# Slot offsets of the second batch's token chunks in the software-pipelined tail block

A Trainium2 kernel in raw Bass, reviewed for correctness before it was run.

## The reference

~~~python
import numpy as np
import jax
import jax.numpy as jnp
def _softmax(x, axis=-1):
    return jax.nn.softmax(x, axis=axis)
def _gelu(x):
    return jax.nn.gelu(x, approximate=True)
def _silu(x):
    return jax.nn.silu(x)
def _sigmoid(x):
    return jax.nn.sigmoid(x)
def _layernorm(x, axis=-1, eps=1e-05):
    m = jnp.mean(x, axis=axis, keepdims=True)
    v = jnp.var(x, axis=axis, keepdims=True)
    return (x - m) / jnp.sqrt(v + eps)
def _scatter_add(tgt, idx, src, axis=0):
    return tgt.at[idx].add(src)
def _segment_sum(src, seg, n):
    return jax.ops.segment_sum(src, seg, n)
kernel_name = 'mk_seq_preln_d2_jaxref_r8_4a1d2a'
def setup_inputs(seed: int=0):
    np.random.seed(seed)
    _w = jnp.asarray
    def _L0_attn_setup():
        import math
        import jax, jax.numpy as jnp
        import numpy as np
        NUM_HEADS = 16
        NUM_BUCKETS = 32
        def _relative_position_bucket(relative_position):
            num_buckets = NUM_BUCKETS
            n = jnp.maximum(-relative_position, 0)
            max_exact = num_buckets // 2
            is_small = n < max_exact
            n_safe = jnp.maximum(n, 1).astype(jnp.float32)
            val_if_large = max_exact + (jnp.log(n_safe / max_exact) / math.log(num_buckets / max_exact) * (num_buckets - max_exact)).astype(jnp.int32)
            val_if_large = jnp.minimum(val_if_large, num_buckets - 1)
            return jnp.where(is_small, n, val_if_large)
        key = jax.random.key(seed)
        ks = jax.random.split(key, 8)
        B, S, D = (2, 256, 128)
        s = 1.0 / math.sqrt(D)
        return {'hidden_states': jax.random.normal(ks[0], (B, S, D), jnp.float32), 'Wq': jax.random.normal(ks[1], (D, D), jnp.float32) * s, 'bq': jnp.zeros((D,), jnp.float32), 'Wk': jax.random.normal(ks[2], (D, D), jnp.float32) * s, 'bk': jnp.zeros((D,), jnp.float32), 'Wv': jax.random.normal(ks[3], (D, D), jnp.float32) * s, 'bv': jnp.zeros((D,), jnp.float32), 'rel_bias': jax.random.normal(ks[4], (NUM_BUCKETS, NUM_HEADS), jnp.float32) * 0.02}
    _L0_attn_in = _L0_attn_setup()
    def _L0_ffn_setup():
        import jax, jax.numpy as jnp
        import numpy as np
        DIM = 128
        def _reference_tuple_inner(x, W_r, W_k, W_v, mu_r, mu_k):
            B, T, C = x.shape
            x_prev = jnp.concatenate([jnp.zeros((B, 1, C), x.dtype), x[:, :-1, :]], axis=1)
            xr = mu_r * x + (1.0 - mu_r) * x_prev
            xk = mu_k * x + (1.0 - mu_k) * x_prev
            r = jax.nn.sigmoid(jnp.einsum('btc,dc->btd', xr, W_r))
            k = jnp.einsum('btc,dc->btd', xk, W_k)
            k_act = jnp.square(jax.nn.relu(k))
            out = r * jnp.einsum('btc,dc->btd', k_act, W_v)
            new_state = x[:, -1, :]
            return (out, new_state)
        key = jax.random.key(seed)
        ks = jax.random.split(key, 6)
        B, T, C = (8, 256, DIM)
        x = jax.random.normal(ks[0], (B, T, C), dtype=jnp.float32)
        s = 1.0 / np.sqrt(C)
        W_r = jax.random.uniform(ks[1], (C, C), jnp.float32, -s, s)
        W_k = jax.random.uniform(ks[2], (C, C), jnp.float32, -s, s)
        W_v = jax.random.uniform(ks[3], (C, C), jnp.float32, -s, s)
        mu_r = jax.random.uniform(ks[4], (C,), jnp.float32)
        mu_k = jax.random.uniform(ks[5], (C,), jnp.float32)
        return {'x': x, 'W_r': W_r, 'W_k': W_k, 'W_v': W_v, 'mu_r': mu_r, 'mu_k': mu_k}
    _L0_ffn_in = _L0_ffn_setup()
    def _L1_attn_setup():
        import jax, jax.numpy as jnp
        import numpy as np
        L, B, D, FF = (512, 4, 128, 512)
        EPS = 1e-05
        def layer_norm(x, w, b):
            mu = jnp.mean(x, axis=-1, keepdims=True)
            var = jnp.var(x, axis=-1, keepdims=True)
            return (x - mu) * jax.lax.rsqrt(var + EPS) * w + b
        def spiral_conv(h, lmlg, theta, last_conv_init):
            seq_len = h.shape[0]
            gamma = jnp.exp(-jnp.exp(lmlg))
            c = gamma * jnp.exp(1j * theta.astype(jnp.complex64))
            n = jnp.arange(seq_len)[:, None]
            filt = jnp.power(c[None, :], n)
            filt_fft = jnp.fft.fft(filt, n=2 * seq_len, axis=0)
            x_fft = jnp.fft.fft(h.astype(jnp.complex64), n=2 * seq_len, axis=0)
            conv = jnp.fft.ifft(filt_fft[:, None, :] * x_fft, axis=0)[:seq_len]
            last_conv = jax.lax.stop_gradient(jnp.broadcast_to(last_conv_init[None, :], (h.shape[1], h.shape[2]))).astype(jnp.complex64)
            conv_with_past = conv + last_conv[None, :, :] * filt[:, None, :] * c[None, None, :]
            return conv_with_past.real * h
        key = jax.random.key(seed)
        ks = jax.random.split(key, 10)
        return {'x': jax.random.normal(ks[0], (L, B, D), dtype=jnp.float32), 'lmlg': jax.random.normal(ks[1], (D,), dtype=jnp.float32), 'theta': jax.random.normal(ks[2], (D,), dtype=jnp.float32), 'last_conv_init': jax.random.normal(ks[3], (D,), dtype=jnp.float32), 'ln_w': jax.random.normal(ks[4], (D,), dtype=jnp.float32) * 0.1 + 1.0, 'ln_b': jax.random.normal(ks[5], (D,), dtype=jnp.float32) * 0.1, 'w1': jax.random.normal(ks[6], (D, FF), dtype=jnp.float32) / np.sqrt(D), 'b1': jax.random.normal(ks[7], (FF,), dtype=jnp.float32) * 0.02, 'w2': jax.random.normal(ks[8], (FF, D), dtype=jnp.float32) / np.sqrt(FF), 'b2': jax.random.normal(ks[9], (D,), dtype=jnp.float32) * 0.02}
    _L1_attn_in = _L1_attn_setup()
    def _L1_ffn_setup():
        import jax, jax.numpy as jnp
        import numpy as np
        DIM = 128
        HIDDEN = 352
        NUM_EXPERTS = 8
        TOP_K = 2
        BATCH, SEQ = (4, 256)
        key = jax.random.key(seed)
        ks = jax.random.split(key, 5)
        x = jax.random.normal(ks[0], (BATCH, SEQ, DIM), dtype=jnp.float32)
        gate_w = jax.random.normal(ks[1], (NUM_EXPERTS, DIM), dtype=jnp.float32) * 0.02
        w1 = jax.random.normal(ks[2], (NUM_EXPERTS, HIDDEN, DIM), dtype=jnp.float32) * 0.02
        w3 = jax.random.normal(ks[3], (NUM_EXPERTS, HIDDEN, DIM), dtype=jnp.float32) * 0.02
        w2 = jax.random.normal(ks[4], (NUM_EXPERTS, DIM, HIDDEN), dtype=jnp.float32) * 0.02
        return {'x': x, 'gate_w': gate_w, 'w1': w1, 'w3': w3, 'w2': w2}
    _L1_ffn_in = _L1_ffn_setup()
    _d = {'L0_attn_hidden_states': _L0_attn_in['hidden_states'], 'L0_attn_Wq': _L0_attn_in['Wq'], 'L0_attn_bq': _L0_attn_in['bq'], 'L0_attn_Wk': _L0_attn_in['Wk'], 'L0_attn_bk': _L0_attn_in['bk'], 'L0_attn_Wv': _L0_attn_in['Wv'], 'L0_attn_bv': _L0_attn_in['bv'], 'L0_attn_rel_bias': _L0_attn_in['rel_bias'], 'L0_ffn_W_r': _L0_ffn_in['W_r'], 'L0_ffn_W_k': _L0_ffn_in['W_k'], 'L0_ffn_W_v': _L0_ffn_in['W_v'], 'L0_ffn_mu_r': _L0_ffn_in['mu_r'], 'L0_ffn_mu_k': _L0_ffn_in['mu_k'], 'L1_attn_lmlg': _L1_attn_in['lmlg'], 'L1_attn_theta': _L1_attn_in['theta'], 'L1_attn_last_conv_init': _L1_attn_in['last_conv_init'], 'L1_attn_ln_w': _L1_attn_in['ln_w'], 'L1_attn_ln_b': _L1_attn_in['ln_b'], 'L1_attn_w1': _L1_attn_in['w1'], 'L1_attn_b1': _L1_attn_in['b1'], 'L1_attn_w2': _L1_attn_in['w2'], 'L1_attn_b2': _L1_attn_in['b2'], 'L1_ffn_gate_w': _L1_ffn_in['gate_w'], 'L1_ffn_w1': _L1_ffn_in['w1'], 'L1_ffn_w3': _L1_ffn_in['w3'], 'L1_ffn_w2': _L1_ffn_in['w2']}
    _x0 = _d['L0_attn_hidden_states']
    _d['L0_attn_hidden_states'] = jax.random.normal(jax.random.fold_in(jax.random.key(seed), 1), (2, 1024, 128), dtype=_x0.dtype)
    del _x0
    return _d
def reference(L0_attn_hidden_states, L0_attn_Wq, L0_attn_bq, L0_attn_Wk, L0_attn_bk, L0_attn_Wv, L0_attn_bv, L0_attn_rel_bias, L0_ffn_W_r, L0_ffn_W_k, L0_ffn_W_v, L0_ffn_mu_r, L0_ffn_mu_k, L1_attn_lmlg, L1_attn_theta, L1_attn_last_conv_init, L1_attn_ln_w, L1_attn_ln_b, L1_attn_w1, L1_attn_b1, L1_attn_w2, L1_attn_b2, L1_ffn_gate_w, L1_ffn_w1, L1_ffn_w3, L1_ffn_w2):
    def _L0_attn_ref(hidden_states, Wq, bq, Wk, bk, Wv, bv, rel_bias):
        import math
        import jax, jax.numpy as jnp
        import numpy as np
        NUM_HEADS = 16
        NUM_BUCKETS = 32
        def _relative_position_bucket(relative_position):
            num_buckets = NUM_BUCKETS
            n = jnp.maximum(-relative_position, 0)
            max_exact = num_buckets // 2
            is_small = n < max_exact
            n_safe = jnp.maximum(n, 1).astype(jnp.float32)
            val_if_large = max_exact + (jnp.log(n_safe / max_exact) / math.log(num_buckets / max_exact) * (num_buckets - max_exact)).astype(jnp.int32)
            val_if_large = jnp.minimum(val_if_large, num_buckets - 1)
            return jnp.where(is_small, n, val_if_large)
        B, S, D = hidden_states.shape
        H = NUM_HEADS
        dh = D // H
        q = (hidden_states @ Wq + bq).reshape(B, S, H, dh)
        k = (hidden_states @ Wk + bk).reshape(B, S, H, dh)
        v = (hidden_states @ Wv + bv).reshape(B, S, H, dh)
        scores = jnp.einsum('bqhd,bkhd->bhqk', q, k) / math.sqrt(dh)
        ctx_pos = jnp.arange(S)[:, None]
        mem_pos = jnp.arange(S)[None, :]
        buckets = _relative_position_bucket(mem_pos - ctx_pos)
        bias = rel_bias[buckets]
        bias = jnp.transpose(bias, (2, 0, 1))
        scores = scores + bias[None]
        attn = jax.nn.softmax(scores, axis=-1)
        context = jnp.einsum('bhqk,bkhd->bqhd', attn, v).reshape(B, S, D)
        return context
    def _L0_ffn_ref(x, W_r, W_k, W_v, mu_r, mu_k):
        import jax, jax.numpy as jnp
        import numpy as np
        DIM = 128
        def _reference_tuple_inner(x, W_r, W_k, W_v, mu_r, mu_k):
            B, T, C = x.shape
            x_prev = jnp.concatenate([jnp.zeros((B, 1, C), x.dtype), x[:, :-1, :]], axis=1)
            xr = mu_r * x + (1.0 - mu_r) * x_prev
            xk = mu_k * x + (1.0 - mu_k) * x_prev
            r = jax.nn.sigmoid(jnp.einsum('btc,dc->btd', xr, W_r))
            k = jnp.einsum('btc,dc->btd', xk, W_k)
            k_act = jnp.square(jax.nn.relu(k))
            out = r * jnp.einsum('btc,dc->btd', k_act, W_v)
            new_state = x[:, -1, :]
            return (out, new_state)
        return _reference_tuple_inner(x, W_r, W_k, W_v, mu_r, mu_k)[0]
    def _L1_attn_ref(x, lmlg, theta, last_conv_init, ln_w, ln_b, w1, b1, w2, b2):
        import jax, jax.numpy as jnp
        import numpy as np
        L, B, D, FF = (512, 4, 128, 512)
        EPS = 1e-05
        def layer_norm(x, w, b):
            mu = jnp.mean(x, axis=-1, keepdims=True)
            var = jnp.var(x, axis=-1, keepdims=True)
            return (x - mu) * jax.lax.rsqrt(var + EPS) * w + b
        def spiral_conv(h, lmlg, theta, last_conv_init):
            seq_len = h.shape[0]
            gamma = jnp.exp(-jnp.exp(lmlg))
            c = gamma * jnp.exp(1j * theta.astype(jnp.complex64))
            n = jnp.arange(seq_len)[:, None]
            filt = jnp.power(c[None, :], n)
            filt_fft = jnp.fft.fft(filt, n=2 * seq_len, axis=0)
            x_fft = jnp.fft.fft(h.astype(jnp.complex64), n=2 * seq_len, axis=0)
            conv = jnp.fft.ifft(filt_fft[:, None, :] * x_fft, axis=0)[:seq_len]
            last_conv = jax.lax.stop_gradient(jnp.broadcast_to(last_conv_init[None, :], (h.shape[1], h.shape[2]))).astype(jnp.complex64)
            conv_with_past = conv + last_conv[None, :, :] * filt[:, None, :] * c[None, None, :]
            return conv_with_past.real * h
        h = layer_norm(x, ln_w, ln_b)
        x = spiral_conv(h, lmlg, theta, last_conv_init) + x
        h = layer_norm(x, ln_w, ln_b)
        h = jax.nn.silu(h @ w1 + b1) @ w2 + b2
        return x + h
    def _L1_ffn_ref(x, gate_w, w1, w3, w2):
        import jax, jax.numpy as jnp
        import numpy as np
        DIM = 128
        HIDDEN = 352
        NUM_EXPERTS = 8
        TOP_K = 2
        BATCH, SEQ = (4, 256)
        orig_shape = x.shape
        xf = x.reshape(-1, x.shape[-1])
        T = xf.shape[0]
        E, K = (gate_w.shape[0], TOP_K)
        scores = jax.nn.softmax(xf @ gate_w.T, axis=-1)
        expert_weights, expert_indices = jax.lax.top_k(scores, K)
        expert_weights = expert_weights / jnp.sum(expert_weights, axis=-1, keepdims=True)
        x_rep = jnp.repeat(xf, K, axis=0)
        flat_idx = expert_indices.reshape(-1)
        y = jnp.zeros_like(x_rep)
        for e in range(E):
            m = (flat_idx == e)[:, None]
            xe = jnp.where(m, x_rep, 0.0)
            h = jax.nn.silu(xe @ w1[e].T) * (xe @ w3[e].T)
            out = h @ w2[e].T
            y = y + jnp.where(m, out, 0.0)
        y = jnp.sum(y.reshape(T, K, -1) * expert_weights[..., None], axis=1)
        return y.reshape(orig_shape)
    x = L0_attn_hidden_states
    x = x + _L0_attn_ref(_layernorm(x, axis=-1), L0_attn_Wq, L0_attn_bq, L0_attn_Wk, L0_attn_bk, L0_attn_Wv, L0_attn_bv, L0_attn_rel_bias)
    x = x + _L0_ffn_ref(_layernorm(x, axis=-1), L0_ffn_W_r, L0_ffn_W_k, L0_ffn_W_v, L0_ffn_mu_r, L0_ffn_mu_k)
    x = x + _L1_attn_ref(_layernorm(x, axis=-1), L1_attn_lmlg, L1_attn_theta, L1_attn_last_conv_init, L1_attn_ln_w, L1_attn_ln_b, L1_attn_w1, L1_attn_b1, L1_attn_w2, L1_attn_b2)
    x = x + _L1_ffn_ref(_layernorm(x, axis=-1), L1_ffn_gate_w, L1_ffn_w1, L1_ffn_w3, L1_ffn_w2)
    return x
_drawn_inputs = setup_inputs
def setup_inputs(seed=0):
    import zlib
    import numpy as np
    out = dict(_drawn_inputs(seed))
    spreads = {'L0_attn_bq': (0.0, 0.774), 'L0_attn_bk': (0.0, 0.8), 'L0_attn_bv': (0.0, 0.1)}
    factors = {'L0_attn_rel_bias': 8.0,
     'L0_ffn_W_r': 2.864,
     'L0_ffn_mu_r': 5.726,
     'L1_attn_b1': 8.0,
     'L1_attn_b2': 6.997,
     'L1_ffn_gate_w': 8.0,
     'L1_ffn_w1': 8.0,
     'L1_ffn_w3': 8.0,
     'L1_ffn_w2': 8.0}
    for name, (base, spread) in spreads.items():
        noise = np.random.default_rng([zlib.crc32(name.encode()), seed]).standard_normal(out[name].shape)
        drawn = base * np.exp(spread * noise) if base else spread * noise
        out[name] = jnp.asarray(drawn.astype(out[name].dtype))
    for name, factor in factors.items():
        out[name] = (out[name] * factor).astype(out[name].dtype)
    return out
~~~

## The kernel before

This version passed the check below.

Parts that the change does not touch are left out, as marked.

~~~python
import concourse.bass as bass
from concourse import mybir
from concourse.alu_op_type import AluOpType as ALU
from contextlib import ExitStack
import numpy as np
F32 = mybir.dt.float32
F32R = mybir.dt.float32r
BF16 = mybir.dt.bfloat16
U32 = mybir.dt.uint32
ACT = mybir.ActivationFunctionType
AX = mybir.AxisListType
B, S, D = 2, 1024, 128
H = 16
DH = D // H
NB = 32
NBLK = S // 128
PAIRS = B * H // 2
BAND = 32
EPS = 1e-5
DIAG, EDGE, STEP, BASED = 0, 256, 416, 544
WCOLS = 800
NPARTS = 416
TERMS = 6
ROW_STEP = 48
ROW_MAX = 51
ROWS = 53
VW = DH + 1
SLOT_TILES = 23
ROUND = float(1.5 * 2 ** 23)
# ... lines 30 to 42 left out
def step_rows():
# ... lines 44 to 49 left out
    rows[13, 160:176] = np.tile(np.arange(NBLK), 2)
    rows[13, 176:192] = np.tile(np.arange(NBLK), 2) + np.repeat(np.arange(2) - 64, NBLK)
# ... lines 52 to 70 left out
AHEAD = 6
MAX_AT = 12
RING = 2 * 16 + 1
KB_BUFS = 4
VALUES_AT = {4: ((0, 0),), 5: ((0, 1), (1, 0)), 6: ((1, 1),), 7: ((2, 0),), 8: ((2, 1),), 9: ((3, 0),), 10: ((3, 1),),
             11: ((4, 0),), 12: ((4, 1),), 13: ((5, 0),), 14: ((5, 1),), 15: ((6, 0),)}
VALUES_AFTER = {0: ((6, 1),), 1: ((7, 0),), 2: ((7, 1),)}
MIX_AT = {(14, 12): ("context", 0), (14, 13): ("context", 1), (15, 3): ("turn", 0), (15, 4): ("turn", 1),
          (15, 5): ("keys", 0), (15, 6): ("gate", 0), (15, 7): ("keys", 1), (15, 8): ("values", 0), (15, 9): ("gate", 1),
          (15, 11): ("values", 1)}
GATE_AT = (7, 10)
# ... lines 82 to 98 left out
class Kept:
    def __init__(self, nc, ctx):
        def sb(name, shape):
            return ctx.enter_context(nc.sbuf_tensor("kept_" + name, shape, F32))
# ... lines 103 to 109 left out
def attention_block(nc, ctx, io, X, XT, XN, CT, CD, ID, later_loads, loaded, bv_added, ctx_out, ctx_in, wt, kept):
    (x, Wq, bq, Wk, bk, Wv, bv, rel, ident_d, flip_d, sel_d, rows_d) = io
    def dram(name, shape, dt=F32):
        return nc.dram_tensor(name, shape, dt, kind="Internal").ap()
    QD, KD = dram("q_parts", (B * D, 3, S), BF16), dram("k_parts", (B * D, 3, S), BF16)
    WD, WPD = dram("bias_vectors", (2 * H, WCOLS - EDGE)), dram("bias_parts", (2 * H, 3, NPARTS), BF16)
    SD = dram("step_rows", (2 * H, 5, S), BF16)
    MD = dram("row_maxima", (PAIRS, 2, 2, S), BF16)
    def sb(name, shape, dt=F32):
        return ctx.enter_context(nc.sbuf_tensor("sb_" + name, shape, dt))
    def pb(name, shape):
        return ctx.enter_context(nc.psum_tensor(name, shape, F32))
    def sem(name):
        return ctx.enter_context(nc.semaphore(name))
    WQ, WK, WV = sb("wq", [D, D]), sb("wk", [D, D]), sb("wv", [D, D])
    BQ, BQS, BK, BV = sb("bq_col", [D, 1]), sb("bq_scaled", [D, 1]), sb("bk_col", [D, 1]), sb("bv_rows", [128, D])
    REL, SEL = sb("rel", [NB, 2 * H]), sb("sel", [NB, WCOLS])
    FLIP, FLIP3, IDB = sb("flip", [128, 128]), sb("flip_3", [96, 128], BF16), sb("ident_b", [128, 128], BF16)
    KRB = sb("key_rows_b", [5, 2 * S], BF16)
    DELTA = sb("far_bias", [128, 2 * H])
    W, WP = sb("bias_w", [2 * H, WCOLS]), sb("bias_w_parts", [2 * H, 3, BASED], BF16)
    STEPS = sb("steps", [2 * H, 5, S], BF16)
    VH = sb("v_by_pair", [128, PAIRS, NBLK, 16])
    QP, KP = (kept.ROWS[:, n:n + 3, :].rearrange("p a t -> p (a t)").bitcast(BF16)
              .rearrange("p (c n t) -> p c n t", c=2, n=3) for n in (0, 3))
    QF, KF = sb("q_full", [128, 2, 512]), sb("k_full", [128, 2, 512])
    ST, MV = sb("ln_stats", [128, 16, 6]), sb("ln_mv", [128, 16, 2])
    VE, RSTD, MHALF = sb("ln_ve", [128, 16]), sb("ln_rstd", [128, 16]), sb("minus_half", [128, 16])
    QO, KO = sb("q_operand", [128, 3, S], BF16), sb("k_operand", [128, 3, 2 * S], BF16)
    TT, TP = sb("bias_tables", [128, 3, 2, 160]), sb("bias_table_parts", [96, 3, 2, 192], BF16)
    VB = sb("v_operand", [128, 3, 2, NBLK, 32])
    P = sb("probs", [128, KB_BUFS, 2, S])
    KR, WR = P[0:5, 3, :, :].rearrange("r c t -> r (c t)"), P[0:2 * H, 2, 0, 0:BASED]
    SC = sb("band_scores", [128, 2, 160])
    MX = sb("max_parts", [128, 3, 2, NBLK, 3])
    M, MHL = sb("row_max", [128, 2, NBLK]), sb("max_high_low", [128, 2, 2, NBLK], BF16)
    MR = sb("max_rows", [32, 128], BF16)
    PA = [pb(f"psA{n}", [128, 512]) for n in range(3)]
    PB = pb("psB", [128, 4 * 512])
    PV = pb("psV", [128, 512])
# ... lines 150 to 161 left out
    LOADS = 2 * (3 + 4 + 1) + 2 + 6
    MXN = [sb(f"m_xn_{c}", [128, 4, D]) for c in range(2)]
    X1 = [XT[:, S + 512 * m:S + 512 * m + 512].rearrange("p (g d) -> p g d", d=D) for m in range(2)]
    XNT = [sb(f"m_xnt_{c}", [128, 513]) for c in range(2)]
    RS, MST, MMV = sb("m_rs", [128, 2, 64]), sb("m_st", [128, 8, 6]), sb("m_mv", [128, 8, 2])
    MVE, MRSTD = sb("m_ve", [128, 2, 2, 4]), sb("m_rstd", [128, 2, 2, 4])
    R1W, K1W, L1W = wt["r"], wt["k"], wt["l1"]
    TURNED, KEYS = (PA[1], PA[2]), (PA[0], PA[2])
    GROUPS = range(4)
# ... lines 171 to 176 left out
    Q_BANKS = (quarter(0), quarter(3), quarter(0), quarter(3))
    K_BANKS = (quarter(1), PA[0][:], quarter(1), quarter(0))
    V_BANKS = (quarter(2), PA[1][:], quarter(2), quarter(1))
# ... lines 180 to 627 left out
        for j in range(3):
            for kb, piece in VALUES_AFTER[j]:
                values(Pair(0, 15), kb, piece)
    @block.vector
    def _(dve):
        own = Chain(dve, s["own_v"])
        for b in range(B):
            tiles = range(NBLK * b, NBLK * b + NBLK)
            for n in tiles:
                if n % 4 == 0:
                    dve.wait_ge(x_in[n // 4], 16)
                own.mark(nc.vector.bn_stats(ST[:, n, :], X[:, n, :]))
            own.settle()
            for n in tiles:
                own.mark(nc.vector.bn_aggr(MV[:, n, :], ST[:, n, :]))
            own.settle()
            nc.vector.tensor_scalar(VE[:, tiles.start:tiles.stop], MV[:, tiles.start:tiles.stop, 1], EPS, None, ALU.add
                                    ).then_inc(s["x_ve"], 1)
        def normed(b):
            dve.wait_ge(s["x_rstd"], b + 1)
            for n in range(NBLK * b, NBLK * b + NBLK):
                nc.vector.tensor_scalar(XN[:, n, :], X[:, n, :], MV[:, n, 0:1], RSTD[:, n:n + 1],
                                        ALU.subtract, ALU.mult).then_inc(s["xn_ready"], 1)
        normed(0)
        dve.wait_ge(s["w_copied"], 1)
        nc.vector.tensor_copy(WP[:, 0, :], W[:, 0:BASED]).then_inc(s["w_high"], 1)
        dve.wait_ge(s["w_high"], 1)
        nc.vector.tensor_tensor(WR, W[:, 0:BASED], WP[:, 0, :], ALU.subtract).then_inc(s["w_rest"], 1)
        dve.wait_ge(s["w_rest"], 1)
        nc.vector.tensor_copy(WP[:, 1, :], WR).then_inc(s["w_mid"], 1)
        dve.wait_ge(s["w_mid"], 1)
        nc.vector.tensor_tensor(WP[:, 2, :], WR, WP[:, 1, :], ALU.subtract).then_inc(s["w_parts"], 1)
        dve.wait_ge(s["w_parts"], 1)
        nc.vector.tensor_copy(STEPS[:, 0:3, :], WP[:, :, STEP:STEP + 1].to_broadcast([2 * H, 3, S])
                              ).then_inc(s["steps_ready"], 1)
        dve.wait_ge(s["flip_in"], 32)
        dve.wait_ge(s["flip_zero"], 1)
        for n in range(3):
            at = 32 * n
            nc.vector.tensor_copy(FLIP3[at:at + 32, 96:128], FLIP[at:at + 32, 96 - at:128 - at]
                                  ).then_inc(s["flip_ready"], 1)
        dve.wait_ge(s["w_in"], 16 * 6)
        nc.vector.tensor_copy(IDB[:], ID[:]).then_inc(s["flip_ready"], 1)
        for c in range(2):
            for full, parts, high, rest, mid, low in ((QF, QP, "q_high", "q_rest0", "q_mid0", "q_low0"),
                                                      (KF, KP, "k_high", "k_rest0", "k_mid0", "k_low0")):
                full, (hi, mi, lo) = full[:, c, :], (parts[:, c, n, :] for n in range(3))
                dve.wait_ge(s[high], c + 1)
                nc.vector.tensor_tensor(full, full, hi, ALU.subtract).then_inc(s[rest], 1)
                dve.wait_ge(s[rest], c + 1)
                nc.vector.tensor_copy(mi, full).then_inc(s[mid], 1)
                dve.wait_ge(s[mid], c + 1)
                nc.vector.tensor_tensor(lo, full, mi, ALU.subtract).then_inc(s[low], 1)
        normed(1)
        def reversed_table(p, a, c0, c1):
            view = TT[:, p.set, a, 159 - c0:160 - c0]
            return bass.AP(view.tensor, view.offset, [list(view.ap[0]), [-1, c1 - c0]])
        def tile_max(p, t):
            a, qb = tile_at(t)
            if t == 0:
                dve.wait_ge(ops_in[p.set], p.use * (16 * LOADS) + 16 * LOADS)
            mx = MX[:, p.set, a, qb, :]
            dve.wait_ge(s["a_ready"], p.n * 32 + (2 * t + 1))
            nc.vector.tensor_reduce(mx[:, 0:1], score_bank(t, 0)[:], AX.X, ALU.max).then_inc(s["a_used"], 1)
            ps, edge = score_bank(t, 1), 0 if qb else BAND
            if t > 1 or p.r:
                dve.wait_ge(s["a_used"], p.n * 32 + 2 * (t - 1))
            dve.wait_ge(s["a_ready"], p.n * 32 + (2 * t + 2))
            nc.vector.tensor_reduce(mx[:, 1:2], ps[:, 0:352 + edge], AX.X, ALU.max)
            nc.vector.tensor_tensor_reduce(SC[:, t % 2, edge:160], ps[:, 352 + edge:512], reversed_table(p, a, edge, 160),
                                           1.0, -3.0e38, ALU.add, ALU.max, mx[:, 2:3]).then_inc(s["a_used"], 1)
        def pair_max(p):
            dve.wait_ge(s["a_used"], p.n * 32 + 32)
            nc.vector.tensor_reduce(M[:], MX[:, p.set, :, :, :], AX.X, ALU.max).then_inc(s["m_step"], 1)
            if p.r:
                dve.wait_ge(s["max_psum"], p.n)
            dve.wait_ge(s["m_step"], p.n * 2 + 1)
            nc.vector.tensor_scalar(MHL[:, 0, :, :], M[:], -1.0, None, ALU.mult
                                    ).then_inc(s["m_step"], 1)
            dve.wait_ge(s["m_step"], p.n * 2 + 2)
            nc.vector.scalar_tensor_tensor(MHL[:, 1, :, :], M[:], -1.0, MHL[:, 0, :, :],
                                           ALU.mult, ALU.subtract).then_inc(s["max_parts"], 1)
        for t in range(16):
            tile_max(Pair(0, 0), t)
        pair_max(Pair(0, 0))
        for t in range(AHEAD):
            tile_max(Pair(0, 1), t)
        def do_pair(p, first=False, left=2):
            for j in range(2 * NBLK):
                q, t = next_tile(p, j, left)
                if q:
                    tile_max(q, t)
                    if t == 15:
                        pair_max(q)
        steady(dve, do_pair)
        V = nc.vector
        dve.wait_ge(loaded, 16 * len(later_loads))
        own.mark(V.tensor_scalar(kept.W4[:], wt["rows"][:, 1, :], float(0.5 / np.pi), 0.25, ALU.mult, ALU.add))
        own.mark(V.tensor_scalar(kept.MU1[:], wt["mu"][:], -1.0, 1.0, ALU.mult, ALU.add))
        own.mark(V.memset(XNT[0][:, 0:1], 0.0))
        own.settle()
        own.mark(V.tensor_scalar(kept.W5[:], kept.W4[:], ROUND, ROUND, ALU.add, ALU.subtract))
        own.settle()
        own.mark(V.tensor_tensor(kept.W5[:], kept.W4[:], kept.W5[:], ALU.subtract))
        own.settle()
        V.tensor_scalar(kept.W4[:], kept.W5[:], 0.4999999, -0.4999999, ALU.min, ALU.max).then_inc(s["m_angle"], 1)
        for n, (now, prev) in enumerate(((R1W, kept.R2W), (K1W, kept.K2W))):
            V.tensor_scalar(prev[:], now[:], kept.MU1[:, n:n + 1], None, ALU.mult).then_inc(s["m_weights"], 1)
        dve.wait_ge(s["m_weights"], 2)
        for n, now in enumerate((R1W, K1W)):
            V.tensor_scalar(now[:], now[:], wt["mu"][:, n:n + 1], None, ALU.mult).then_inc(s["m_weights"], 1)
        dve.wait_ge(s["m_b1"], 1)
        V.tensor_scalar(L1W[:], L1W[:], wt["ln"][:, 0:1], None, ALU.mult).then_inc(s["m_weights"], 1)
        dve.wait_ge(s["m_sums"], 1)
        V.tensor_tensor(kept.B1[:], wt["b1"][:], PA[1][:, 128:132], ALU.add).then_inc(s["m_weights"], 1)
        own.mark(V.reciprocal(RS[:].rearrange("p m h -> p (m h)"), PA[1][:, 0:128]))
        own.settle()
        dve.wait_ge(bv_added, 1)
        def x1(m):
            dve.wait_ge(s["m_ctx"], m + 1)
            V.tensor_tensor(X1[m].rearrange("p g (h w) -> p g h w", w=DH),
                            (PA[2], PA[0])[m][:].rearrange("p (g h w) -> p g h w", g=4, w=DH),
                            RS[:, m, :].rearrange("p (g h o) -> p g h o", g=4, o=1).to_broadcast([128, 4, H, DH]),
                            ALU.mult).then_inc(s["m_x1"], 1)
            dve.wait_ge(s["m_x1"], m + 1)
            own.mark(V.tensor_tensor(X1[m], X1[m], X[:, 4 * m:4 * m + 4, :], ALU.add))
            own.settle()
        def stats(m, src, second):
            for g in GROUPS:
                own.mark(V.bn_stats(MST[:, 4 * m + g, :], src[:, g, :]))
            own.settle()
            for g in GROUPS:
                own.mark(V.bn_aggr(MMV[:, 4 * m + g, :], MST[:, 4 * m + g, :]))
            own.settle()
            var = MMV[:, 4 * m:4 * m + 4, 1]
            ins = V.tensor_scalar(MVE[:, m, 0, :], var, EPS, None, ALU.add)
            if second:
                own.mark(ins)
                ins = V.tensor_scalar(MVE[:, m, 1, :], var, 1.0 + EPS, EPS * EPS, ALU.mult, ALU.add)
                own.settle()
            ins.then_inc(s["m_ve2" if second else "m_ve"], 1)
        def normed_group(m, src, dst, w):
            for g in GROUPS:
                yield V.tensor_scalar(dst[:, g, :], src[:, g, :], MMV[:, 4 * m + g, 0:1], MRSTD[:, m, w, g:g + 1],
                                      ALU.subtract, ALU.mult)
        for m in range(2):
            x1(m)
            stats(m, X1[m], False)
        for m in range(2):
            dve.wait_ge(s["m_rstd"], m + 1)
            for ins in normed_group(m, X1[m], MXN[m], 0):
                ins.then_inc(s["m_xn"], 1)
        for m in range(2):
            dve.wait_ge(s["m_turned"], m + 1)
            V.tensor_copy(XNT[m][:, 1:513], TURNED[m][:]).then_inc(s["m_xnt"], 1)
            if m == 0:
                dve.wait_ge(s["m_xnt"], 1)
                own.mark(V.tensor_copy(XNT[1][:, 0:1], XNT[0][:, 512:513]))
                own.settle()
        for m in range(2):
            dve.wait_ge(s["m_k"], m + 1)
            V.tensor_scalar(QF[:, m, :], KEYS[m][:], 0.0, None, ALU.max).then_inc(s["m_relu"], 1)
            dve.wait_ge(s["m_relu"], m + 1)
            V.tensor_tensor(KF[:, m, :], QF[:, m, :], QF[:, m, :], ALU.mult).then_inc(s["m_ka"], 1)
        for m in range(2):
            dve.wait_ge(s["m_gate"], m + 1)
            dve.wait_ge(s["m_v"], m + 1)
            own.mark(V.scalar_tensor_tensor(keys_of(QF, m), MXN[m][:], 1.0, quarter_of(KEYS[m]), ALU.add, ALU.mult))
            own.settle()
            own.mark(V.scalar_tensor_tensor(kept.X2[m], keys_of(QF, m), 0.5, X1[m], ALU.mult, ALU.add))
            own.settle()
            stats(m, kept.X2[m], True)
        for m in range(2):
            dve.wait_ge(s["m_rstd2"], m + 1)
            for w, dst in ((1, kept.HH[m]), (0, kept.A[m])):
                for ins in normed_group(m, kept.X2[m], dst, w):
                    own.mark(ins)
            own.settle()
            for n, op in ((3, ALU.mult), (4, ALU.add)):
                own.mark(V.tensor_tensor(kept.HH[m], kept.HH[m], wt["rows"][:, n, :].rearrange("p (o d) -> p o d", o=1)
                                         .to_broadcast([128, 4, D]), op))
                own.settle()
        dve.wait_ge(s["m_gamma"], 2)
        dve.wait_ge(s["m_cosine"], 1)
        init = wt["rows"][:, 2, :]
        own.mark(V.tensor_tensor(kept.CR[:], kept.W2[:], kept.W5[:], ALU.mult))
        own.mark(V.tensor_tensor(kept.W1[:], kept.W2[:], kept.W2[:], ALU.mult))
        own.mark(V.tensor_tensor(kept.W4[:], kept.W5[:], kept.W5[:], ALU.mult))
        own.settle()
        own.mark(V.tensor_tensor(kept.CI[:], kept.CR[:], init, ALU.mult))
        own.mark(V.tensor_scalar(kept.W2[:], kept.W4[:], 2.0, -1.0, ALU.mult, ALU.add))
        own.mark(V.tensor_tensor(kept.W5[:], kept.W1[:], init, ALU.mult))
        own.settle()
        own.mark(V.tensor_tensor(kept.CI2[:], kept.W5[:], kept.W2[:], ALU.mult))
        own.settle()
FF = 512
NE, HID = 8, 352
MROWS = (128, 128, 96)
CH = 4
HALF = NBLK
START = (-22, -19, 0, 3)
FIRST = (22, 22, 0, 0)
AT = {"ctx": 0, "x1": 1, "stats1": 3, "rstd1": 5, "norm1": 6, "turn1": 8, "xnt": 9, "k_r": 10, "relu": 12, "v": 14,
      "x2": 15, "stats2": 17, "rstd2": 19, "norm2": 20, "spiral": 22, "prev": 24, "stats4": 26, "rstd4": 28,
      "norm4": 29, "turn2": 31, "h2t": 32, "up": 33, "down": 37, "x3": 40, "stats5": 41, "rstd5": 43, "norm5": 44,
      "turn3": 46, "xmt": 47, "logits": 48, "top": 49, "gap": 50, "gates": 51}
LAST = START[-1] + AT["gates"] + 3
TILES = 2 * SLOT_TILES
TILES_FROM = START[1] + AT["gates"] + 5
SLOTS = TILES_FROM + TILES + 5
TABLE = 3 * SLOT_TILES
RING_X, RING_Y = 8, 5
GATHERED, SCATTERED = 6, 3
def tail_weights(nc, ctx, w):
    def sb(name, shape, dt=F32):
        return ctx.enter_context(nc.sbuf_tensor("wt_" + name, shape, dt))
    t = {"r": sb("r", [D, D]), "k": sb("k", [D, D]), "v": sb("v", [D, D]),
         "mu": sb("mu", [D, 2]), "rows": sb("rows", [128, 6, D]), "ln": sb("ln", [D, 2]), "l1": sb("l1", [D, FF]),
         "b1": sb("b1", [128, 4]), "l2": sb("l2", [128, 4, D]), "gate": sb("gate", [D, NE]),
         "iota": sb("iota", [128, NE]), "tri": sb("tri", [128, 128]), "numbers": sb("numbers", [128, 192]), "lane": sb("lane", [128, 1]),
         "w1": sb("w1", [D, NE, HID]), "w3": sb("w3", [D, NE, HID]), "w2": sb("w2", [128, NE, 3, D])}
    loads = [(t["r"][:], w["W_r"]), (t["k"][:], w["W_k"]), (t["v"][:], w["W_v"]),
             (t["mu"][:, 0:1], w["mu_r"].rearrange("(p o) -> p o", o=1)),
             (t["mu"][:, 1:2], w["mu_k"].rearrange("(p o) -> p o", o=1)),
             (t["ln"][:, 0:1], w["ln_w"].rearrange("(p o) -> p o", o=1)),
             (t["ln"][:, 1:2], w["ln_b"].rearrange("(p o) -> p o", o=1)),
             (t["l1"][:], w["l1_w1"]), (t["b1"][:], w["b1"]),
             (t["l2"][:], w["l1_w2"].rearrange("(m p) d -> p m d", p=128)),
             (t["gate"][:], w["gate_w"]), (t["iota"][:], w["iota"].partition_broadcast(128)),
             (t["tri"][:], w["rows"][5:13, :].rearrange("r (q c) -> (r q) c", c=128)),
             (t["numbers"][:], w["rows"][13, 0:192].partition_broadcast(128)),
             (t["lane"][:], w["rows"][13, 32:160].rearrange("(p o) -> p o", o=1)),
             (t["w1"][:], w["w1"]), (t["w3"][:], w["w3"])]
    for n, name in enumerate(("lmlg", "theta", "init", "ln_w", "ln_b", "b2")):
        loads.append((t["rows"][:, n, :], w[name].partition_broadcast(128)))
    for m, rows in enumerate(MROWS):
        loads.append((t["w2"][0:rows, :, m, :], w["w2"][:, 128 * m:128 * m + rows, :].rearrange("e p d -> p e d")))
    return t, loads
def tail_block(nc, ctx, t, kept, ident, X, XT, XN_ALL, CT, CD, ctx_out, ctx_in, out):
    def sb(name, shape, dt=F32):
        return ctx.enter_context(nc.sbuf_tensor("t_" + name, shape, dt))
    names = ("own_v own_p sums xn1 t1 xnt k_psum r_psum relu ka gate_r v_psum h_norm a_norm prev "
             "xn4 t4 h2t up_hid hid l2_psum xm t5 xmt logits gap gap_tanh weights ones e12 ranks te "
             "one_hots table hx_psum hx u_psum v_up silu hm y_psum ys own_a").split()
    s = {n: ctx.enter_context(nc.semaphore("t_" + n)) for n in names}
    def sems(name, n):
        return [ctx.enter_context(nc.semaphore(f"t_{name}{k}")) for k in range(n)]
    pos_ready, xm_out = sems("pos_ready", 2), sems("xm_out", CH)
    x_in, y_out = sems("x_in", RING_X), sems("y_out", RING_Y)
    y_in, stored = sems("y_in", 4), sems("stored", 2)
    ve_ready, rstd_ready, nb_ready = (sems(n, CH) for n in ("ve", "rstd", "nb"))
    XMD = [nc.dram_tensor(f"rows_x{h}", (S, D), F32, kind="Internal").ap() for h in range(2)]
    YD = [nc.dram_tensor(f"rows_y{h}", (2 * S, D), F32, kind="Internal").ap() for h in range(2)]
    def per_chunk(name, shape):
        return [sb(f"{name}{c}", shape) for c in range(CH)]
    def second_batch(name, shape, first=(None, None)):
        return list(first) + [sb(f"{name}{c}", shape) for c in (2, 3)]
    XN, KR, KA, TH, Y = (per_chunk(n, [128, 4, D]) for n in ("xn", "kr", "ka", "th", "y"))
    X1 = second_batch("x1", [128, 4, D])
    X2, A, HH = (second_batch(n, [128, 4, D], first) for n, first in (("x2", kept.X2), ("a", kept.A), ("hh", kept.HH)))
    XNT = second_batch("xnt", [128, 513])
    U, H2T, XMT, XY = KR, KR, KA, TH
    HIDT = [sb(f"hidt{n}", [128, 4, 512]) for n in range(2)]
    G = [sb(f"prev{n}", [128, 4, D]) for n in range(2)]
    XM = XN_ALL
    RS, ST = per_chunk("rs", [128, 64]), per_chunk("st", [128, 4, 6])
    MV, VE, RSTD, NB = (per_chunk(n, shape) for n, shape in (("mv", [128, 4, 2]), ("ve", [128, 2, 4]),
                                                             ("rstd", [128, 2, 4]), ("nb", [128, 2, 4])))
    MHALF, HOLD = sb("mhalf", [128, 8]), sb("hold", [128, 1])
    R1W, R2W, K1W, K2W, L1W, B1 = t["r"], kept.R2W, t["k"], kept.K2W, t["l1"], kept.B1
    CR, CI, CI2 = kept.CR, kept.CI, kept.CI2
    TRI, ONES = sb("tri", [128, 128], BF16), sb("ones", [128, 128], BF16)
    LG, M8, I8 = per_chunk("lg", [128, 4, 8]), per_chunk("m8", [128, 4, 8]), [sb(f"i8{c}", [128, 4, 8], U32) for c in range(CH)]
    IF, DL, EX = per_chunk("if", [128, 4, 2]), per_chunk("dl", [128, 4]), per_chunk("ex", [128, 4])
    RW, EW = sb("rw", [128, 16]), sb("ew", [128, 16])
    E1, E2 = sb("e1", [128, 16, NE]), sb("e2", [128, 16, NE])
    E12 = sb("e12", [128, 2, HALF + 1, NE], BF16)
    TL, CUM, BASE, OH = (sb(n, [128, 2, NE]) for n in ("tl", "cum", "base", "one8"))
    POSE, PQ, PF = sb("pos_e", [128, HALF, NE]), sb("pos_q", [128, 2, HALF, NE]), sb("pos_f", [128, 2, HALF])
    TILE, LANE = sb("slot_tile", [128, 2 * HALF]), sb("slot_lane", [128, 2 * HALF])
    IN_LANE = sb("in_lane", [128, 2 * HALF, 128], BF16)
    IN_TILE, WHO = sb("in_tile", [128, 2 * HALF, SLOT_TILES], BF16), sb("who", [128, 2 * HALF, 3, SLOT_TILES], BF16)
    WHOF, TOKF = sb("who_f", [128, 3, SLOT_TILES]), sb("token_f", [128, 2, SLOT_TILES])
    TOK, PLACE = ([sb(f"{n}{h}", [128, SLOT_TILES], U32) for h in range(2)] for n in ("token", "place"))
    CMP, TEF = sb("cmp", [128, SLOT_TILES, NE]), sb("te_f", [128, SLOT_TILES])
    TE = [sb(f"te{h}", [128, SLOT_TILES], U32) for h in range(2)]
    XS, YS = sb("xs", [128, RING_X, D]), sb("ys", [128, RING_Y, D])
    SU, HM, HX = sb("su", [128, 2, HID]), sb("hm", [128, 2, 384]), CT
    YG = XT[:].rearrange("p (j d) -> p j d", d=D)
    BANK = [ctx.enter_context(nc.psum_tensor(f"bank{n}", [128, 512], F32)) for n in range(8)]
    R0, R1 = BANK[0::2], BANK[1::2]
    U_PS, V_PS, HX_PS, Y_PS = BANK[0:4]
    RANK, WHO_PS = (R1[1], R1[3]), (R0[1], R0[3])
    LMLG, THETA, INIT, LNW, LNB, B2 = (t["rows"][:, n, :] for n in range(6))
    GROUPS = range(4)
    COMBINE = SLOT_TILES + 8
    MIXED = (2, 2, 0, 0)
    def wide(row):
        return row.rearrange("p (o d) -> p o d", o=1).to_broadcast([128, 4, D])
    def flat(tile):
        return tile[:].rearrange("p g d -> p (g d)")
    def quarter(bank):
        return bank[:].rearrange("p (g d) -> p g d", g=4)
    def chunks_at(slot):
        return [(c, slot - START[c]) for c in range(CH) if START[c] + FIRST[c] <= slot <= START[c] + AT["gates"]]
    def half_at(slot, after):
        return [h for h in range(2) if slot == START[2 * h + 1] + AT["gates"] + (after, 1 + 2 * after)[h]]
    def tile_at_slot(slot):
        n = slot - TILES_FROM - 2
        return [n] if -2 <= n < TILES + 3 else []
    out_v = out.rearrange("b (n p) d -> p (b n) d", p=128)
    block = ctx.enter_context(nc.Block())
    @block.sync
    def _(sp):
        context_rows_out(sp, Pair(0, 15), CT, CD, ctx_out)
        for n in range(3):
            sp.wait_ge(ctx_out[n], 64 + 64 * (6 - (n > 0)))
        context_in(sp, 1, XT, XN_ALL, CD, ctx_in)
        def rows_out(c):
            sp.wait_ge(s["xm"], c + 1)
            sp.dma_start(XMD[c // 2].rearrange("(n p) d -> p n d", p=128)[:, 4 * (c % 2):4 * (c % 2) + 4, :],
                         XM[:, 4 * c:4 * c + 4, :]).then_inc(xm_out[c], 16)
        def results_in(h):
            for b in range(RING_Y):
                sp.wait_ge(y_out[b], 16 * len(range(b, (h + 1) * SLOT_TILES, RING_Y)))
            for g in range(4):
                if h:
                    sp.wait_ge(s["weights"], CH + g + 1)
                sp.dma_start(YG[:, 4 * g:4 * g + 4, :], YD[h].rearrange("(j p) d -> p j d", p=128)[:, 4 * g:4 * g + 4, :]
                             ).then_inc(y_in[g], 16)
        def half_out(h):
            for n in range(4):
                i = HALF * h + 2 * n
                sp.wait_ge(s["weights"], CH + i // 2 + 1)
                sp.dma_start(out_v[:, i:i + 2, :], X[:, i:i + 2, :]).then_inc(stored[h], 16)
        for c in range(CH):
            rows_out(c)
        for h in range(2):
            results_in(h)
            half_out(h)
        for h in range(2):
            sp.wait_ge(stored[h], 64)
    @block.gpsimd
    def _(pool):
        own = Chain(pool, s["own_p"])
        own.mark(pool.memset(MHALF[:], -0.5))
        own.mark(pool.memset(ONES[:], 1.0))
        own.mark(pool.memset(E12[:, :, HALF:HALF + 1, :], 0.0))
        own.mark(pool.memset(OH[:], 1.0))
        own.mark(pool.memset(HM[:, :, HID:384], 0.0))
        own.settle()
        pool.tensor_copy(TRI[:], t["tri"][:]).then_inc(s["ones"], 1)
        def rstd(c, n):
            pool.wait_ge(ve_ready[c], n + 1 - MIXED[c])
            w = 2 if n == 1 else 1
            pool.tensor_tensor(RSTD[c][:, 0:w, :], VE[c][:, 0:w, :], MHALF[:, 0:4 * w].rearrange("p (w g) -> p w g", w=w),
                               ALU.pow).then_inc(rstd_ready[c], 1)
        def gather(n):
            h, k = divmod(n, SLOT_TILES)
            if k == 0:
                pool.wait_ge(pos_ready[h], 1)
                pool.wait_ge(xm_out[2 * h], 16)
                pool.wait_ge(xm_out[2 * h + 1], 16)
            if n >= RING_X:
                pool.wait_ge(s["hx_psum"], n - RING_X + 1)
            pool.indirect_dma_start(XS[:, n % RING_X, :], None, XMD[h],
                                    bass.IndirectOffsetOnAxis(TOK[h][:, k:k + 1], 0)).then_inc(x_in[n % RING_X], 16)
        def scatter(n):
            h, k = divmod(n, SLOT_TILES)
            pool.wait_ge(s["ys"], n + 1)
            pool.indirect_dma_start(YD[h], bass.IndirectOffsetOnAxis(PLACE[h][:, k:k + 1], 0), YS[:, n % RING_Y, :], None,
                                    bounds_check=2 * S - 1, oob_is_err=False).then_inc(y_out[n % RING_Y], 16)
        for slot in range(SLOTS):
            for c, k in chunks_at(slot):
                if k == AT["rstd1"]:
                    rstd(c, 0)
                if k == AT["rstd2"]:
                    rstd(c, 1)
                if k == AT["prev"] and c < 2:
                    own.mark(pool.tensor_tensor(G[c][:], HH[c][:], wide(CR[:]), ALU.mult))
                    own.settle()
                    pool.tensor_tensor(G[c][:], G[c][:], wide(CI2[:]), ALU.add).then_inc(s["prev"], 1)
                if k == AT["rstd4"]:
                    rstd(c, 2)
                if k == AT["rstd5"]:
                    rstd(c, 3)
            for n in tile_at_slot(slot):
                if 0 <= n - SCATTERED < TILES:
                    scatter(n - SCATTERED)
                if n == -2:
                    for m in range(GATHERED - 1):
                        gather(m)
                elif n + GATHERED < TILES:
                    gather(n + GATHERED)
    @block.scalar
    def _(act):
        own = Chain(act, s["own_a"])
        def normed(c, n, src, dst, w=0):
            for g in GROUPS:
                ins = nc.scalar.activation(dst[:, g, :], src[:, g, :], ACT.Identity, scale=RSTD[c][:, w, g:g + 1],
                                           bias=NB[c][:, w, g:g + 1])
# ... lines 1029 to 1218 left out
    def _(dve):
        V = nc.vector
# ... lines 1221 to 1430 left out
def program(nc, a, out):
    ctx = ExitStack()
    with ctx:
        X = ctx.enter_context(nc.sbuf_tensor("x", [128, B * NBLK, D], F32))
        XT = ctx.enter_context(nc.sbuf_tensor("xn_T", [128, B * S], F32))
        XN = ctx.enter_context(nc.sbuf_tensor("xn", [128, 16, D], F32))
        CT = ctx.enter_context(nc.sbuf_tensor("context_T", [128, 3, 512], F32))
        ID = ctx.enter_context(nc.sbuf_tensor("sb_ident", [128, 128], F32))
        CD = nc.dram_tensor("context_rows", (PAIRS, 2, VW, S), F32, kind="Internal").ap()
        loaded, bv_added, ctx_in = (ctx.enter_context(nc.semaphore(n)) for n in ("loaded", "bv_added", "ctx_in"))
        ctx_out = [ctx.enter_context(nc.semaphore(f"ctx_out{n}")) for n in range(3)]
# ... lines 1442 to 1453 left out
def kernel(**inputs):
# ... lines 1455 to 1474 left out
    aps = {n[3:]: nc.dram_tensor(n, a.shape, _mybir.dt.from_np(a.dtype), kind="ExternalInput").ap()
           for n, a in arrays.items()}
    out = nc.dram_tensor("out", (B, S, D), F32, kind="ExternalOutput").ap()
# ... lines 1478 to 1481 left out
~~~

## The change

The tail block issues its work by numbered slots: four token chunks start at the slots in `START`, and the expert tiles run from `TILES_FROM` on. The change starts chunks 2 and 3, the second batch, nine slots later. Their up, down and routing stages then run beside the first half's expert tiles. Stage order and the three-slot spacing within a batch stay the same.

~~~diff
--- before.py
+++ after.py
@@ -824,9 +824,9 @@
 NE, HID = 8, 352
 MROWS = (128, 128, 96)
 CH = 4
 HALF = NBLK
-START = (-22, -19, 0, 3)
+START = (-22, -19, 9, 12)
 FIRST = (22, 22, 0, 0)
 AT = {"ctx": 0, "x1": 1, "stats1": 3, "rstd1": 5, "norm1": 6, "turn1": 8, "xnt": 9, "k_r": 10, "relu": 12, "v": 14,
       "x2": 15, "stats2": 17, "rstd2": 19, "norm2": 20, "spiral": 22, "prev": 24, "stats4": 26, "rstd4": 28,
       "norm4": 29, "turn2": 31, "h2t": 32, "up": 33, "down": 37, "x3": 40, "stats5": 41, "rstd5": 43, "norm5": 44,
~~~

## The check

The check is the build for the chip, then a run in the instruction-level simulator with its race detector on. The run must end, and the outputs must be finite and agree with the reference within bounds. The ways it can end:

A. it passes
B. a data race: two accesses to the same memory (SBUF, PSUM or DRAM) that nothing orders, a PSUM bank conflict among them
C. a semaphore race: a wait that different increments can meet, or an increment or clear that is not ordered with a wait and can change what the wait sees
D. deadlock or hang: instructions wait on each other for ever, whether the build finds the cycle, the simulator stops, or the run times out
E. NaN or inf turns up in an output or on the way
F. wrong values: finite, but they differ from the reference by more than the check allows
G. a read of memory that was never written or still holds another tile's data, or an access out of bounds
H. the build refuses the kernel: no space, an operand or instruction that the hardware rules do not allow, or a check of the builder such as low-precision accumulation
I. the chip stops the program with an error

## The review, before the run

**What moves.** `TILES_FROM = START[1] + AT["gates"] + 5` = 37 and `SLOTS` = 37 + 46 + 5 = 88 do not depend on `START[2:]`. Every tile action therefore stays in its slot, with n = slot − 39. Chunk 3 moves: logits from slot 51 to 60, top to 61, gap to 62, gates from 54 to 63. `half_at` for h = 1 moves from 55 + 2·after to 64 + 2·after. The first half still routes from slot 32 on.

**Least trusted place: GpSimd's first gather of the second half.** `gather(n + GATHERED)` reaches tile 23 at n = 17, which is slot 56. There k == 0, so Pool executes `pool.wait_ge(pos_ready[h], 1)` for h = 1. Positions for h = 1 come after chunk 3's gates (slot 63) in VectorE's order and need the rank and table steps at slots 64 and 66 on VectorE and TensorE. Pool stands in slot 56 until those engines pass slot 64 in their own in-order streams. The question is whether they can get there without Pool.

- **YS ring.** In slot 56 the scatter precedes the gather, so the last scatter issued is tile 14. `RING_Y` is 5, so YS slots for tiles 15 to 19 can be refilled. Tile 20 reuses slot 0, which needs tile 15's scatter (`y_out[0]` at 64). That scatter is Pool's slot 57, behind the blocked gather. `tile_at_slot` ends at n = TILES + 2, so a tile's last stage is at most three slots after its base, and ys(20) falls at slot 62 or earlier. YS comes from PSUM. By the Trainium skill's PSUM page GpSimd has no PSUM access, so VectorE or ScalarE writes YS and sticks by slot 62. If it is VectorE, gates at 63 are never reached.
- **XS ring.** Tile 23's transpose on TensorE needs `x_in[7]` at 48, from the gather that Pool has not issued. Its base slot is 62. Its y must still follow by slot 65, so the transpose cannot sit much later than 62. TensorE's rank matmuls for h = 1 come at slot 64 at the earliest, and the `WHO_PS` table matmul later still. TensorE waits for the gather, the gather for `pos_ready[1]`, and `pos_ready[1]` for TensorE.

Either cycle alone suffices. The old numbers escaped: half steps at 55 and 57 precede the point near slot 62 where the rings run dry. Pool stalled in slot 56 but was released. Nine more slots exceed the lookahead of `GATHERED = 6` and `RING_Y = 5`. Moving the tile start or the second half's gathers with `START` would be needed.

**Checked and found safe.**
- Pool's own chunk work: chunk 3's `rstd5` is at 12 + 43 = 55, just before the blocked slot. Nothing of `rstd` sits behind the gather.
- Per-stage counters such as `s["xm"]`: chunk order per stage remains 0, 1, 2, 3, so `c + 1` waits keep their meaning.
- `xm_out[2]` and `xm_out[3]`: norm5 at slots 53 and 56 does not need tile 23, so these arrive.
- XM aliases `XN_ALL`, where `context_in` places data for batch 1. Chunks 2 and 3 use it early, with ctx at slots 9 and 12, before chunk 0's norm5 at slot 22.
- YG aliases XT. `results_in(0)` waits for all first-half scatters, long after chunk 3's x1 at slot 13.
- HIDT and `kept` buffers shared by batches: the second batch uses them later than before, so the distance grows.
- PSUM: the listing hides chunk bank use. `RANK`/`WHO_PS` place h = 1 in banks 7 and 6, away from the tile banks 0 to 3. A new overlap there is the main alternative.
- Shapes, dtypes, SBUF sizes and arithmetic do not change.

A: 4%, B: 4%, C: 2%, D: 87%, E: 0.5%, F: 1%, G: 1%, H: 0.3%, I: 0.2%

Forecast: D

## The result

The version deadlocked.

~~~text
DeadlockException: Deadlock detected!
simulate(): machine quiescent with 8 timeline(s) still parked — deadlock:
  core 0 I-10354: parked on DeviceAcquire { device: Engine { engine: PE, component: WAIT_STAGE }, role: OTHER, parts: DeviceParts { mask: 65535, mode: 0 } }
  core 0 I-10354: parked on SemWait { wait: SyncWait { sync_type: semaphore, id: 199, ant_name: Some("t_x_in7"), wait_mode: sem_ge_imm, wait_value: Some(48), wait_reg: None }, receive_overhead_ns: 29 }
  core 0 I-10356: parked on DeviceAcquire { device: Engine { engine: PE, component: WAIT_STAGE }, role: OTHER, parts: DeviceParts { mask: 65535, mode: 0 } }
  core 0 I-12203: parked on SemWait { wait: SyncWait { sync_type: semaphore, id: 243, ant_name: Some("t_y_psum"), wait_mode: sem_ge_imm, wait_value: Some(20), wait_reg: None }, receive_overhead_ns: 11 }
  core 0 I-8196: parked on SemWait { wait: SyncWait { sync_type: semaphore, id: 198, ant_name: Some("t_y_out0"), wait_mode: sem_ge_imm, wait_value: Some(80), wait_reg: None }, receive_overhead_ns: 0 }
  core 0 I-8421: parked on SemWait { wait: SyncWait { sync_type: semaphore, id: 247, ant_name: Some("t_pos_ready1"), wait_mode: sem_ge_imm, wait_value: Some(1), wait_reg: None }, receive_overhead_ns: 8 }
  core 0 I-8893: parked on SemWait { wait: SyncWait { sync_type: semaphore, id: 237, ant_name: Some("t_hx_psum"), wait_mode: sem_ge_imm, wait_value: Some(24), wait_reg: None }, receive_overhead_ns: 8 }
  core 0 I-8895: parked on DeviceAcquire { device: Engine { engine: Activation, component: WAIT_STAGE }, role: OTHER, parts: DeviceParts { mask: 65535, mode: 0 } }
  Core 0: DVE waits for PE, PE waits for PL, PL waits for DVE.
  Core 0: DVE is stuck at I-12203 (EventSemaphore, just before kernel.py:1406): t_y_psum (Sem243) is 19 and must be >= 20. PE I-10377 (Matmult, kernel.py:1204) would add 1, but comes 7 instructions after I-10354, where PE is stuck; 26 more instructions would add to it.
  Core 0: PE is stuck at I-10354 (Matmult, kernel.py:1194): t_x_in7 (Sem199) is 32 and must be >= 48. PL I-8425 (DMACopy, kernel.py:993) would add 16, but comes 3 instructions after I-8421, where PL is stuck; 2 more instructions would add to it.
  Core 0: PL is stuck at I-8421 (EventSemaphore, just before kernel.py:993): t_pos_ready1 (Sem247) is 0 and must be >= 1. DVE I-12313 (TensorScalarPtr, kernel.py:1391) would add 1, but comes 65 instructions after I-12203, where DVE is stuck.
[cut]
~~~

## The repair

A later version passed the same check. Against the failing version:

~~~diff
--- before.py
+++ after.py
@@ -819,28 +819,29 @@
         own.mark(V.tensor_tensor(kept.W5[:], kept.W1[:], init, ALU.mult))
         own.settle()
         own.mark(V.tensor_tensor(kept.CI2[:], kept.W5[:], kept.W2[:], ALU.mult))
         own.settle()
 FF = 512
 NE, HID = 8, 352
 MROWS = (128, 128, 96)
 CH = 4
 HALF = NBLK
-START = (-22, -19, 9, 12)
+START = (-22, -19, 6, 9)
 FIRST = (22, 22, 0, 0)
 AT = {"ctx": 0, "x1": 1, "stats1": 3, "rstd1": 5, "norm1": 6, "turn1": 8, "xnt": 9, "k_r": 10, "relu": 12, "v": 14,
       "x2": 15, "stats2": 17, "rstd2": 19, "norm2": 20, "spiral": 22, "prev": 24, "stats4": 26, "rstd4": 28,
       "norm4": 29, "turn2": 31, "h2t": 32, "up": 33, "down": 37, "x3": 40, "stats5": 41, "rstd5": 43, "norm5": 44,
       "turn3": 46, "xmt": 47, "logits": 48, "top": 49, "gap": 50, "gates": 51}
 LAST = START[-1] + AT["gates"] + 3
 TILES = 2 * SLOT_TILES
 TILES_FROM = START[1] + AT["gates"] + 5
-SLOTS = TILES_FROM + TILES + 5
+GAP = max(0, START[CH - 1] + AT["gates"] + 4 - TILES_FROM - SLOT_TILES)
+SLOTS = TILES_FROM + TILES + GAP + 5
 TABLE = 3 * SLOT_TILES
 RING_X, RING_Y = 8, 5
 GATHERED, SCATTERED = 6, 3
 def tail_weights(nc, ctx, w):
     def sb(name, shape, dt=F32):
         return ctx.enter_context(nc.sbuf_tensor("wt_" + name, shape, dt))
     t = {"r": sb("r", [D, D]), "k": sb("k", [D, D]), "v": sb("v", [D, D]),
          "mu": sb("mu", [D, 2]), "rows": sb("rows", [128, 6, D]), "ln": sb("ln", [D, 2]), "l1": sb("l1", [D, FF]),
          "b1": sb("b1", [128, 4]), "l2": sb("l2", [128, 4, D]), "gate": sb("gate", [D, NE]),
@@ -927,20 +928,25 @@
     def flat(tile):
         return tile[:].rearrange("p g d -> p (g d)")
     def quarter(bank):
         return bank[:].rearrange("p (g d) -> p g d", g=4)
     def chunks_at(slot):
         return [(c, slot - START[c]) for c in range(CH) if START[c] + FIRST[c] <= slot <= START[c] + AT["gates"]]
     def half_at(slot, after):
         return [h for h in range(2) if slot == START[2 * h + 1] + AT["gates"] + (after, 1 + 2 * after)[h]]
     def tile_at_slot(slot):
-        n = slot - TILES_FROM - 2
-        return [n] if -2 <= n < TILES + 3 else []
+        return [n for n in range(-2, TILES + 3) if slot == slot_of(n)]
+    def slot_of(n):
+        return TILES_FROM + 2 + n + (GAP if n >= SLOT_TILES - 2 else 0)
+    def gathers_at(slot):
+        table = START[CH - 1] + AT["gates"] + 4
+        return [n for n in range(TILES)
+                if slot == max(TILES_FROM, slot_of(n - GATHERED), table if n >= SLOT_TILES else 0)]
     out_v = out.rearrange("b (n p) d -> p (b n) d", p=128)
     block = ctx.enter_context(nc.Block())
     @block.sync
     def _(sp):
         context_rows_out(sp, Pair(0, 15), CT, CD, ctx_out)
         for n in range(3):
             sp.wait_ge(ctx_out[n], 64 + 64 * (6 - (n > 0)))
         context_in(sp, 1, XT, XN_ALL, CD, ctx_in)
         def rows_out(c):
@@ -1008,23 +1014,20 @@
                     own.settle()
                     pool.tensor_tensor(G[c][:], G[c][:], wide(CI2[:]), ALU.add).then_inc(s["prev"], 1)
                 if k == AT["rstd4"]:
                     rstd(c, 2)
                 if k == AT["rstd5"]:
                     rstd(c, 3)
             for n in tile_at_slot(slot):
                 if 0 <= n - SCATTERED < TILES:
                     scatter(n - SCATTERED)
-                if n == -2:
-                    for m in range(GATHERED - 1):
-                        gather(m)
-                elif n + GATHERED < TILES:
-                    gather(n + GATHERED)
+            for n in gathers_at(slot):
+                gather(n)
     @block.scalar
     def _(act):
         own = Chain(act, s["own_a"])
         def normed(c, n, src, dst, w=0):
             for g in GROUPS:
                 ins = nc.scalar.activation(dst[:, g, :], src[:, g, :], ACT.Identity, scale=RSTD[c][:, w, g:g + 1],
                                            bias=NB[c][:, w, g:g + 1])
             return ins
         def step(c, k):
~~~

## Which parts matter

Each of these was run through the same check:

- only the part of the repair at lines 828 to 828 (from `START = (-22, -19, 9, 12)`) of the failing version: deadlocked, as before
- only the part of the repair at lines 837 to 837 (from `SLOTS = TILES_FROM + TILES + 5`) of the failing version: deadlocked, as before
- the repair without its part at lines 828 to 828 (from `START = (-22, -19, 9, 12)`) of the failing version: passed the check
- the repair without its part at lines 1017 to 1021 (from `if n == -2:`) of the failing version: passed the check

## Why

**The fault.** `START = (-22, -19, 9, 12)` delays the second batch by nine slots. `TILES_FROM = START[1] + AT["gates"] + 5` stays at 37, because it looks only at the first batch. The 46 expert tiles therefore keep their slots, with n = slot − 39, while the table that tells tiles 23 and up which rows to gather comes nine slots later.

**The three waits, each placed in its engine's order.**
- Pool: `gather(n + GATHERED)` reaches tile 23 at n = 17, slot 56. Tile 23 has h = 1 and k == 0, so `pool.wait_ge(pos_ready[h], 1)` (I-8421) stands ahead of the gather itself (I-8425, kernel.py:993).
- PE: I-10354 waits for `t_x_in7` ≥ 48. With `RING_X` = 8, ring slot 7 serves tiles 7, 15 and 23, so 32 means that two have arrived and 48 needs tile 23. In PE's order this stands ahead of I-10377, which would raise `t_y_psum` to 20. That is tile 19: 19 increments made, one due and 26 more give 46.
- DVE: I-12203 waits for `t_y_psum` ≥ 20. It stands 65 instructions ahead of I-12313, which would raise `t_pos_ready1`.

So DVE waits for PE, PE for Pool, and Pool for DVE. The other parked lines are victims. `t_hx_psum` ≥ 24 is tile 23 again. `t_y_out0` ≥ 80 is the wait in `results_in(0)`: 16 × len(range(0, 23, 5)).

**Why the earlier numbers escaped.** The repair's `slot_of` delays every n ≥ `SLOT_TILES - 2` = 21, which suggests that tile 23 is first needed in slot 60. Its `table` is `START[CH - 1] + AT["gates"] + 4`: 58 with 3, but 67 with 12. Pool's wait at slot 56 existed before the change too. It was harmless because nothing that leads to `pos_ready[1]` stood behind a wait for tile 23 in PE's or DVE's order.

**What cures it.** `GAP` together with `tile_at_slot`/`slot_of` inserts empty tile slots. With `START[3]` = 9, `GAP` is 4 and n = 21 moves to slot 64, which equals `table`. With 12 it is 7 and slot 67. By then PE and DVE have passed the second half's table work, so the three orders no longer form a ring. This is a cure of the instruction order, not a silencing of the checker.

**What the runs of parts decide.**
- `START` at (6, 9) alone still deadlocked: its table slot, 64, is past 60. The repair without that line passed, so the retreat is not needed.
- Lines 837 alone still deadlocked: they only lengthen `SLOTS`, and nothing moves a tile.
- The repair without lines 1017 to 1021 passed, so the `gathers_at` loop on Pool is not needed. Pool may keep waiting in slot 56, because PE and DVE now get through the table work on tiles Pool has already gathered, and YS refills up to tile 18 need only scatters up to tile 13.

What remains is `GAP`, the longer `SLOTS` and the new `tile_at_slot`. `slot_of` cannot work without `GAP`, and the longer `SLOTS` makes room for the delayed last tiles. These lines as the whole repair, with both optional parts left out at once, were not run.

**Not settled.** The PE and DVE stage code is left out of the listing, so slot 60 and the slot of the `pos_ready` step are inferred from the repair. The order of the instructions comes from the tool. The largest workable `START[3]` without a gap was not run; the `GAP` formula puts it at 5.

## On a chip

It would hang a chip too: the ring is built from semaphore waits in three engines' instruction orders, and no timing releases it. The Trainium skill, "Debugging Trainium Hangs", lists an unsatisfiable set of semaphore waits as a cause of hangs, and names `NRT_TIMEOUT` or status 1204 for an execute that outlives the timeout; a run on a chip is not shown.

## The review in hindsight

The forecast was right. The deciding steps were to note that `TILES_FROM` had not moved, to count `gather(n + GATHERED)` to tile 23 at slot 56, and to compare the slot near which the other engines run out of gathered tiles with the second half's steps at slot 64 and later. Pool's slot 56 against the gates alone does not decide: the run without lines 1017 to 1021 keeps that gather in slot 56 with the gates at 60, and passed.

Of its two cycles, the one reported is the second, through `x_in[7]` at 48. Its closing link, "`pos_ready[1]` for TensorE", went by rank matmuls. The tool shows an earlier link: VectorE waiting for `t_y_psum` ≥ 20. The YS cycle was not reached, since VectorE stopped one tile before tile 20.

The "point near slot 62" came from upper bounds, tile 20's last stage and tile 23's base slot. The repair's n ≥ 21 points to slot 60, which is earlier, so the bounds stand. The stage code is left out, so this could not be read.

One real flaw is the suggested remedy "the second half's gathers". Moving those alone leaves PE waiting for `x_in[7]` ahead of tile 19's output, so the ring would remain by the same count (not run). The repair's new `tile_at_slot` moves the tile stages instead, and the run without the changed gather loop passed. The other suggestion, moving the tile start, was not run.

## What to carry to other kernels

When one start offset in a slot-scheduled pipeline changes, recompute every other offset that consumes its product; here `TILES_FROM` followed `START[1]` only, while tiles 23 and up depended on `START[3]`. For each engine, write down the slot of its first wait on the product and the slot where the producer raises it, then see whether anything ahead of the producer needs that waiter. Delaying the load alone is not enough when the consuming engines still meet the missing tile ahead of the work that makes the table. More slots at the end do not help either: the run that only lengthened `SLOTS` deadlocked as before.
